# A change to a kernel

A Trainium2 kernel in Tile for eight cores. Each change is traced through the code before it is run; then its result is given, and at the end why.

## The inputs

From the reference program:

~~~python
kernel_name = 'mk_cond_resid_d2_seqx_r4_e79297'
~~~

The reference program's inputs, by name, type and shape, before any split over the cores:

~~~text
x: bfloat16 [128, 64, 256]
cond_2048: bfloat16 [128, 512]
L0_cond_W_in: bfloat16 [1024, 256]
L0_cond_W_conv: bfloat16 [512, 1, 4]
L0_cond_b_conv: bfloat16 [512]
L0_cond_ln_g: bfloat16 [512]
L0_cond_ln_b: bfloat16 [512]
L0_cond_W_xproj: bfloat16 [48, 512]
L0_cond_W_dt: bfloat16 [16, 16]
L0_cond_b_dt: bfloat16 [16]
L0_cond_A_log: bfloat16 [16]
L0_cond_D: bfloat16 [512]
L0_cond_W_out: bfloat16 [256, 512]
L1_cond_q_weight: bfloat16 [256, 256]
L1_cond_k_weight: bfloat16 [256, 256]
L1_cond_v_weight: bfloat16 [256, 256]
L1_cond_w_weight: bfloat16 [256, 256]
L1_cond_u_weight: bfloat16 [256, 256]
~~~

## The kernel

This version passes the check below. Parts that the changes do not touch are left out, as marked.

~~~python
from contextlib import ExitStack
import numpy as np
import concourse.bass as bass
from concourse import mybir
from concourse.act_funcs import IDENTITY_SAT15_5
from concourse.dve_ops import TENSOR_ADD_SAT
F32 = mybir.dt.float32
F16 = mybir.dt.float16
BF = mybir.dt.bfloat16
AF = mybir.ActivationFunctionType
ALU = mybir.AluOpType
AX = mybir.AxisListType
# ... lines 13 to 16 left out
def host_constants():
# ... lines 18 to 21 left out
    mask8 = np.broadcast_to(mask8, (128, 8, 16)).reshape(128, 128)
    selT = (tokt[:, None] == np.arange(16)[None, :]).astype(np.float32)
    mbn = (np.arange(128)[:, None] // 16 == np.arange(8)[None, :]).astype(np.float32)
    nsel = (np.arange(128)[:, None] % 16 == np.arange(16)[None, :]).astype(np.float32)
    par = (np.arange(128) // 16) % 4
    parm = (par[:, None] == np.arange(4)[None, :]).astype(np.float32)
    c32 = np.concatenate([mask8, selT, mbn, nsel, parm], 1).astype(np.float32)
# ... lines 29 to 50 left out
def kernel(tc, ins, outs):
# ... lines 52 to 54 left out
    V, S, T, G, Y = nc.vector, nc.scalar, nc.tensor, nc.gpsimd, nc.sync
# ... lines 56 to 60 left out
    scrX = nc.dram_tensor("x1scr", [16, 64, 256], F16)
    def row(name):
        return ins[name][:].rearrange("(o d) -> o d", o=1)
    es = ExitStack()
    P = es.enter_context(tc.tile_pool(name="persist", bufs=1))
    esS = ExitStack()
    PS = esS.enter_context(tc.tile_pool(name="scanp", bufs=1))
    esA = ExitStack()
    PA = esA.enter_context(tc.tile_pool(name="pha", bufs=1))
    k32 = P.tile([128, 172], F32, name="k32")
    k16 = P.tile([128, 1216], F16, name="k16")
    win = PA.tile([128, 8, 256], BF, name="win")
    wc = PA.tile([128, 4, 4], BF, name="wc")
    wv = ins["L0_cond_W_in"][:, :].rearrange("(c p) i -> p c i", p=128)
    G.dma_start(out=k16[:], in_=d16[:, :])
    Y.dma_start(out=win[:, 0:4], in_=wv[:, 0:4])
    S.dma_start(out=wc[:], in_=ins["L0_cond_W_conv"][:, :, :].rearrange("(c p) o k -> p c (o k)", p=128))
    xt = [[P.tile([128, 256], BF, name=f"xt{s}{k}") for k in range(4)] for s in range(2)]
    def load_x(eng, s, k):
        eng.dma_start(out=xt[s][k][:], in_=x[8 * s:8 * s + 8, 16 * k:16 * k + 16, :].rearrange("b t i -> t b i"))
    load_x(S, 0, 0)
    load_x(Y, 1, 0)
    temb = PA.tile([64, 512], BF, name="temb")
    S.dma_start(out=temb[:], in_=cond[:, :].unsqueeze(0).broadcast_to([4, 16, 512]))
    load_x(Y, 0, 1)
    bconv = PA.tile([128, 512], BF, name="bconv")
    G.dma_start(out=bconv[64:65, :], in_=row("L0_cond_b_conv"))
    load_x(Y, 1, 1)
    wx = PA.tile([48, 512], BF, name="wx")
    wx3 = PA.tile([16, 512], BF, name="wx3")
    wdt = PA.tile([16, 16], BF, name="wdt")
    G.dma_start(out=wx[:], in_=ins["L0_cond_W_xproj"][:, :])
    G.dma_start(out=wx3[:], in_=ins["L0_cond_W_xproj"][32:48, :])
    G.dma_start(out=wdt[:], in_=ins["L0_cond_W_dt"][:, :])
    lng = PA.tile([128, 512], BF, name="lng")
    lnb = PA.tile([128, 512], BF, name="lnb")
    Y.dma_start(out=lng[:], in_=row("L0_cond_ln_g").broadcast_to([128, 512]))
    Y.dma_start(out=lnb[:], in_=row("L0_cond_ln_b").broadcast_to([128, 512]))
    bdtA = PA.tile([128, 2, 16], BF, name="bdtA")
    G.dma_start(out=bdtA[:, 0, :], in_=row("L0_cond_b_dt").broadcast_to([128, 16]))
    G.dma_start(out=bdtA[:, 1, :], in_=row("L0_cond_A_log").broadcast_to([128, 16]))
    G.dma_start(out=k32[:], in_=d32[:, :])
    for k in range(2, 4):
        for s in range(2):
            load_x(Y, s, k)
    Y.dma_start(out=win[:, 4:8], in_=wv[:, 4:8])
    I16 = k16[:, 0:128]
    selt = k16[:, 128:640].rearrange("p (s f c) -> p s f c", s=2, f=2)
    cum = k16[0:4, 640:704]
    oh4 = k16[0:4, 704:1216]
    m8 = k32[:, 0:128].rearrange("p (b n) -> p b n", b=8)
    selT32 = k32[:, 128:144]
    mbn = k32[:, 144:152]
    nsel = k32[:, 152:168]
    parmask = k32[:, 168:172]
    Dcol = PA.tile([128, 4], BF, name="Dcol")
    G.dma_start(out=Dcol[:], in_=ins["L0_cond_D"][:].rearrange("(c p) -> p c", p=128))
    wo = PA.tile([128, 2, 512], BF, name="wo")
    wat = PA.tile([128, 5, 2, 256], BF, name="wat")
    for i, nm in enumerate(("q", "k", "v", "w", "u")):
        Y.dma_start(out=wat[:, i], in_=ins[f"L1_cond_{nm}_weight"][:, :].rearrange("(c p) i -> p c i", p=128))
    s12 = PA.tile([16, 512], BF, name="s12")
    Y.dma_start(out=s12[:], in_=cond[:, :])
    Y.dma_start(out=wo[:], in_=ins["L0_cond_W_out"][:, :].rearrange("(c p) i -> p c i", p=128))
    s1rep = P.tile([128, 2, 256], BF, name="s1rep")
    for s in range(2):
        Y.dma_start(out=s1rep[:, s, :], in_=cond[8 * s:8 * s + 8, 0:256].unsqueeze(0).broadcast_to([16, 8, 256]))
    ohrt = P.tile([128, 2, 512], F16, name="ohrt")
    V.memset(ohrt[:], 0.0)
    Y.dma_start(out=ohrt[0:16], in_=dohr[:, :].rearrange("p (r c) -> p r c", r=2))
    woT = P.tile([128, 4, 256], BF, name="woT")
    waT = P.tile([128, 5, 2, 256], BF, name="waT")
    qs = P.tile([128, 2, 16], F32, name="qs")
    vs = P.tile([128, 2, 16], F32, name="vs")
    wurep = P.tile([128, 8, 512], F16, name="wurep")
    qT = P.tile([128, 2, 2, 8, 64], F16, name="qT")
    km = P.tile([128, 2, 4, 2, 8, 64], F16, name="km")
    vsT = P.tile([128, 2, 2, 8, 64], F16, name="vsT")
    vd = P.tile([128, 16, 272], F16, name="vd")
    x1n = P.tile([128, 8, 256], F16, name="x1n")
    nhalf = P.tile([128, 2], F32, name="nhalf")
    V.memset(nhalf[:], -0.5)
    half = P.tile([128, 2], F32, name="half")
    V.memset(half[:], 0.5)
    zero16 = P.tile([128, 16], F32, name="zero16")
    V.memset(zero16[:], 0.0)
# ... lines 147 to 153 stand in the diff
    xn = [[PS.tile([128, 512], F16, name=f"xn{s}{k}") for k in range(4)] for s in range(2)]
    Sst = [[None] * 4 for s in range(2)]
    Cb = [[PS.tile([128, 16, 8], F16, name=f"Cb{s}{k}") for k in range(4)] for s in range(2)]
    a1T = [PS.tile([128, 16], F32, name=f"a1T{k}") for k in range(4)]
    Pc = [PS.tile([128, 16], F32, name=f"Pc{k}") for k in range(4)]
    iP = [PS.tile([128, 16], F32, name=f"iP{k}") for k in range(4)]
    Lp = [PS.tile([128, 2, 16], F32, name=f"Lp{k}") for k in range(4)]
    yg = [PS.tile([128, 4, 2, 128], F16, name=f"yg{k}") for k in range(4)]
    Irep = PS.tile([128, 128, 16], F16, name="Irep")
    bd = [PS.tile([128, 2, 16], F16, name=f"bd{k}") for k in range(4)]
    xT = PA.tile([128, 2, 2, 536], BF, name="xT")
    V.memset(xT[:, :, :, 0:24], 0.0)
    R = PA.tile([128, 512], F16, name="R")
    V.memset(R[:], 0.0)
    wcT = PA.tile([128, 2, 4, 512], BF, name="wcT")
    wgT = PA.tile([128, 2, 512], BF, name="wgT")
    wxT = PA.tile([128, 4, 48], F16, name="wxT")
    winT = PA.tile([128, 2, 512], BF, name="winT")
    cbc = PA.tile([128, 4, 512], BF, name="cbc")
# ... lines 173 to 178 stand in the diff
    for c in range(4):
        T.transpose(pw[:, c * 128:(c + 1) * 128], wc[:, c, :], Ibf[:])
    wcT4 = wk.tile([4, 512], F16, name="wcT4", bufs=1)
    V.tensor_copy(wcT4[:], pw[:])
    for lag in range(4):
        pb = ps.tile([128, 512], F32, name="xc")
        T.matmul(pb[:], lhsT=oh4[:, (3 - lag) * 128:(4 - lag) * 128], rhs=wcT4[:], start=True, stop=True)
        S.copy(cbc[:, lag, :], pb[:])
    pt = ps.tile([128, 2, 512], BF, name="tp", bufs=2)
    for c in range(4):
        for kc in range(2):
            T.transpose(pt[:, kc, c * 128:(c + 1) * 128], win[:, c, kc * 128:(kc + 1) * 128], Ibf[:])
    V.tensor_copy(winT[:], pt[:])
    for lag in range(4):
        V.tensor_tensor(out=wcT[:, :, lag, :], in0=winT[:], in1=cbc[:, lag:lag + 1, :].broadcast_to([128, 2, 512]), op=ALU.mult)
    def prep_x(k):
        for s in range(2):
            pt = ps.tile([128, 2, 128], BF, name="tp", bufs=2)
            for kc in range(2):
                T.transpose(pt[:, kc, :], xt[s][k][:, kc * 128:(kc + 1) * 128], Ibf[:])
            S.copy(xT[:, :, s, 24 + 128 * k:152 + 128 * k], pt[:])
    prep_x(0)
    pc = ps.tile([64, 512], F32, name="pp", bufs=1)
# ... lines 202 to 208 stand in the diff
            T.transpose(px[:, c, :], wx[:, c * 128:(c + 1) * 128], Ibf[0:48, 0:48])
        V.tensor_copy(wxT[:, :, 0:32], px[:, :, 0:32])
        pd = ps.tile([16, 16], BF, name="sm", bufs=1)
        T.transpose(pd[:], wdt[:], Ibf[0:16, 0:16])
        wdtT = wk.tile([16, 16], BF, name="wdtT", bufs=1)
        V.tensor_copy(wdtT[:], pd[:])
        pd2 = ps.tile([128, 4, 16], F32, name="sm", bufs=1)
        for c in range(4):
            T.matmul(pd2[:, c, :], lhsT=wx3[:, c * 128:(c + 1) * 128], rhs=wdtT[:], start=True, stop=True)
        V.tensor_copy(wxT[:, :, 32:48], pd2[:])
        pt = ps.tile([128, 2, 512], BF, name="tp", bufs=2)
        for c in range(4):
# ... lines 221 to 236 stand in the diff
            first = True
            for lag in range(4):
                for kc in range(2):
                    o = (16 * k + 3 - lag) * 8
                    T.matmul(xc[:], lhsT=xT[:, kc, s, o:o + 128], rhs=wcT[:, kc, lag, :], start=first, stop=False)
                    first = False
# ... lines 243 to 284 stand in the diff
        for s in range(2):
# ... lines 286 to 321 stand in the diff
            for q in range(nch):
                r = slice(q * w, (q + 1) * w)
                eng.tensor_tensor(out=sv[:, r], in0=Irep[:, r], in1=bd[k][:, s, :].unsqueeze(1).broadcast_to([128, w, 16]), op=ALU.mult)
    def gates(s):
        for c in range(4):
            pg = ps.tile([128, 512], F32, name="xc")
            for kc in range(2):
# ... lines 329 to 346 stand in the diff
            T.transpose(pt[:, d, c * 128:(c + 1) * 128], wo[:, c, d * 128:(d + 1) * 128], Ibf[:])
    S.copy(woT[:], pt[:])
    wsq = wk.tile([128, 5, 512], BF, name="wsq", bufs=1)
    for i in range(5):
        pt = ps.tile([128, 2, 256], BF, name="tp", bufs=2)
        for c in range(2):
            for kc in range(2):
                T.transpose(pt[:, kc, c * 128:(c + 1) * 128], wat[:, i, c, kc * 128:(kc + 1) * 128], Ibf[:])
        S.copy(waT[:, i], pt[:])
        wf = waT[:, i].rearrange("p k o -> p (k o)")
        V.tensor_tensor(out=wsq[:, i], in0=wf, in1=wf, op=ALU.mult)
    psq = ps.tile([128, 4, 16], BF, name="tp", bufs=2)
    for c in range(4):
        T.transpose(psq[:, c, :], s12[:, c * 128:(c + 1) * 128], Ibf[0:16, 0:16])
    sT = wk.tile([128, 4, 16], F32, name="sT", bufs=1)
    S.copy(sT[:], psq[:])
    sq = wk.tile([128, 4, 16], BF, name="sq", bufs=1)
    V.tensor_tensor(out=sq[:], in0=sT[:], in1=sT[:], op=ALU.mult)
    pdc = ps.tile([128, 5, 2, 16], F32, name="tp", bufs=2)
    for i in range(5):
        for oc in range(2):
            for kc in range(2):
                T.matmul(pdc[:, i, oc, :], lhsT=wsq[:, i, kc * 256 + oc * 128:kc * 256 + oc * 128 + 128],
# ... lines 370 to 379 stand in the diff
    V.scalar_tensor_tensor(out=qf, in0=dc[:, 0, :], scalar=0.25, in1=dc[:, 1, :], op0=ALU.mult, op1=ALU.mult)
    V.tensor_tensor(out=vf, in0=dc[:, 2, :], in1=sT[:, 2:4, :].rearrange("p a b -> p (a b)"), op=ALU.mult)
    dcw = wk.tile([128, 4, 16], F16, name="dcw", bufs=1)
    V.tensor_copy(dcw[:], dc[:, 3:5, :].rearrange("p a (b c) -> p (a b) c", b=2))
    pwu = ps.tile([16, 4, 128], F16, name="tp", bufs=2)
    for j in range(4):
        T.transpose(pwu[:, j, :], dcw[:, j, :], I16)
    wu16 = wk.tile([16, 512], F16, name="wu16", bufs=1)
    V.tensor_copy(wu16[:], pwu[:].rearrange("p a b -> p (a b)"))
    Y.dma_start(out=scr[:, :], in_=wu16[:])
    sc4 = scr[:, :].rearrange("(p two) i -> two p i", two=2)
    for h in range(2):
# ... lines 392 to 521 stand in the diff
                    T.matmul(pv[64 * l:64 * l + 64, b], lhsT=xlT[:, kc, s, 4 * g + b, :], rhs=wvl[kc][:, :, l, :],
                             start=(kc == 0), stop=(kc == 1), skip_group_check=True, tile_position=(0, 64 * l))
# ... lines 524 to 549 stand in the diff
    obuf = [PO.tile([128, 256], BF, name=f"obuf{p}") for p in range(8)]
    every = [PO.tile([128, 8, 256], BF, name=f"every{p}") for p in range(8)]
    cc = es.enter_context(tc.collective(replica_groups=[list(range(8))], shared_outs=[e[:] for e in every], sems=8))
# ... lines 553 to 562 stand in the diff
                for r in range(2):
# ... lines 564 to 588 stand in the diff
                T.matmul(po[64 * b2:64 * b2 + 64, j], lhsT=pT[:, j, 64 * b2:64 * b2 + 64], rhs=vd[:, 2 * p + b2, j * 34:j * 34 + 34],
                         start=True, stop=True, skip_group_check=True, tile_position=(0, 64 * b2))
        rc = wb.tile([128, 8, 2], F32, name="rc")
# ... lines 592 to 606 stand in the diff
        for oc in range(2):
# ... lines 608 to 629 stand in the diff
~~~

## The check

Each version is built for the chip and then run in the instruction-level simulator with its race detector on. The run must end, and the outputs must be finite and agree with the reference within bounds. A version can fail by a data race, a semaphore race, a deadlock, NaN or inf, wrong values, a read of memory that it has not written, or a refusal by the build. The simulator fills memory that was never written with NaN and refuses most reads of bytes that still belong to an earlier tile. Tile gives a tile its slot at its first write; tiles of one tag take their slots in the order in which the code first writes them, while other ready work may be reordered; a deadlock over slots is found when the kernel is built.

## Change 1, to the kernel above

~~~diff
--- before.py
+++ after.py
@@ -147,7 +147,7 @@
     xlT = P.tile([128, 2, 2, 8, 64], F16, name="xlT")
     mTs = [P.tile([128, 128], F16, name=f"mT{i}") for i in range(2)]
     for m in mTs:
-        V.memset(m[:], 0.0)
+        G.memset(m[:], 0.0)
     gT = PS.tile([128, 4, 2, 512], F16, name="gT")
     xnT = PS.tile([128, 4, 2, 512], F16, name="xnT")
     diagD = PS.tile([128, 4, 128], F16, name="diagD")
@@ -173,6 +173,7 @@
     psA_es = ExitStack()
     ps = psA_es.enter_context(tc.tile_pool(name="psA", bufs=4, space=PSUM))
     wk = esA.enter_context(tc.tile_pool(name="wkA", bufs=3))
+    man = es.enter_context(tc.manual_schedule(engines={mybir.EngineType.PE, mybir.EngineType.Activation, mybir.EngineType.DVE}))
     Ibf = P.tile([128, 128], BF, name="Ibf")
     V.tensor_copy(Ibf[:], I16)
     pw = ps.tile([4, 512], BF, name="sm", bufs=1)
@@ -202,7 +203,6 @@
     T.matmul(pc[:], lhsT=cum, rhs=wcT4[:], start=True, stop=True)
     V.tensor_tensor(out=R[0:64, :], in0=pc[:], in1=temb[:], op=ALU.mult)
     V.tensor_copy(R[64:65, :], bconv[64:65, :])
-    prep_x(1)
     def prep_misc():
         px = ps.tile([128, 4, 48], BF, name="sm", bufs=1)
         for c in range(4):
@@ -221,16 +221,8 @@
             for kc in range(2):
                 T.transpose(pt[:, kc, c * 128:(c + 1) * 128], win[:, 4 + c, kc * 128:(kc + 1) * 128], Ibf[:])
         S.copy(wgT[:], pt[:])
-    negA = PA.tile([128, 16], F32, name="negA")
-    S.activation(negA[:], bdtA[:, 1, :], AF.Tanh)
-    V.tensor_scalar(out=negA[:], in0=negA[:], scalar1=-0.01, scalar2=None, op0=ALU.mult)
-    G.tensor_copy(Irep[:], I16.unsqueeze(2).broadcast_to([128, 128, 16]))
-    Dc32 = wk.tile([128, 4], F32, name="Dc32", bufs=1)
-    G.tensor_copy(Dc32[:], Dcol[:])
-    mvs, rss, xss, pps = {}, {}, {}, {}
+    mvs, rss, xss, pps, sss, sts = {}, {}, {}, {}, {}, {}
     def conv(k):
-        mv = mvs[k] = wk.tile([128, 2, 2], F32, name="mv")
-        rs = rss[k] = wk.tile([128, 2], F32, name="rs")
         xss[k] = []
         for s in range(2):
             xc = ps.tile([128, 512], F32, name="xc")
@@ -243,42 +235,56 @@
             T.matmul(xc[:], lhsT=selt[:, s, min(k, 1), :], rhs=R[:], start=False, stop=True)
             xs = wk.tile([128, 512], F16, name="xs", bufs=6)
             S.activation(xs[:], xc[:], AF.Silu)
+            xss[k].append(xs)
+    def bn(k):
+        mv = mvs[k] = wk.tile([128, 2, 2], F32, name="mv")
+        rs = rss[k] = wk.tile([128, 2], F32, name="rs")
+        for s in range(2):
             st = wk.tile([128, 6], F32, name="st")
-            V.bn_stats(st[:], xs[:])
+            V.bn_stats(st[:], xss[k][s][:])
             V.bn_aggr(mv[:, s, :], st[:])
-            xss[k].append(xs)
         ve = wk.tile([128, 2], F32, name="ve")
         V.tensor_scalar(out=ve[:], in0=mv[:, :, 1], scalar1=1e-5, scalar2=None, op0=ALU.add)
         G.tensor_tensor(out=rs[:], in0=ve[:], in1=nhalf[:], op=ALU.pow)
-    def normalize(k):
+    def nrm(k):
         mv, rs = mvs[k], rss[k]
-        ss = wk.tile([128, 2], F32, name="ss")
-        pp = ps.tile([128, 2, 48], F32, name="pp", bufs=1)
-        for s in range(2):
-            xq = xn[s][k]
+        for s in range(2):
             xh = wk.tile([128, 512], F16, name="xh", bufs=3)
             V.tensor_scalar(out=xh[:], in0=xss[k][s][:], scalar1=mv[:, s, 0:1], scalar2=rs[:, s:s + 1], op0=ALU.subtract, op1=ALU.mult)
-            (V if k == 0 else G).tensor_tensor(out=xh[:], in0=xh[:], in1=lng[:], op=ALU.mult)
-            V.tensor_tensor(out=xq[:], in0=xh[:], in1=lnb[:], op=ALU.add)
+            V.tensor_tensor(out=xh[:], in0=xh[:], in1=lng[:], op=ALU.mult)
+            V.tensor_tensor(out=xn[s][k][:], in0=xh[:], in1=lnb[:], op=ALU.add)
+    def sqr(k):
+        ss = sss[k] = wk.tile([128, 2], F32, name="ss")
+        for s in range(2):
             junk = wk.tile([128, 512], F16, name="junk", bufs=2)
-            S.activation(junk[:], xq[:], AF.Square, accum_out=ss[:, s:s + 1])
+            S.activation(junk[:], xn[s][k][:], AF.Square, accum_out=ss[:, s:s + 1])
+    def tr(k):
+        for s in range(2):
             ptx = ps.tile([128, 4, 128], F16, name="tp", bufs=2)
             for c in range(4):
-                T.transpose(ptx[:, c, :], xq[:, c * 128:(c + 1) * 128], I16)
+                T.transpose(ptx[:, c, :], xn[s][k][:, c * 128:(c + 1) * 128], I16)
             S.copy(xnT[:, :, s, k * 128:(k + 1) * 128], ptx[:])
+    def xp(k):
+        pp = ps.tile([128, 2, 48], F32, name="pp", bufs=1)
+        for s in range(2):
             for c in range(4):
                 T.matmul(pp[:, s, :], lhsT=xnT[:, c, s, k * 128:(k + 1) * 128], rhs=wxT[:, c, :], start=(c == 0), stop=(c == 3))
         nm = wk.tile([128, 2], F32, name="nm")
-        V.tensor_scalar(out=nm[:], in0=ss[:], scalar1=1.0, scalar2=None, op0=ALU.min)
+        V.tensor_scalar(out=nm[:], in0=sss[k][:], scalar1=1.0, scalar2=None, op0=ALU.min)
         G.tensor_tensor(out=nm[:], in0=nm[:], in1=half[:], op=ALU.pow)
         pc = wk.tile([128, 2, 48], F32, name="pc")
         V.tensor_copy(pc[:], pp[:])
         a = wk.tile([128, 2, 16], F32, name="a")
         V.tensor_tensor(out=a[:], in0=pc[:, :, 32:48], in1=bdtA[:, 0:1, :].broadcast_to([128, 2, 16]), op=ALU.add)
         S.activation(a[:], a[:], AF.Tanh)
-        pps[k] = (pc, nm, a)
-    def coefs(k):
-        pp, nm, a = pps[k]
+        Ecs = []
+        for s in range(2):
+            Ec = wk.tile([128, 8, 16], F16, name="Ec", bufs=4)
+            V.tensor_tensor(out=Ec[:], in0=pc[:, s, 16:32].unsqueeze(1).broadcast_to([128, 8, 16]), in1=m8, op=ALU.mult)
+            Ecs.append(Ec)
+        pps[k] = (pc, nm, a, Ecs)
+    def c1(k):
+        pp, nm, a, Ecs = pps[k]
         V.tensor_tensor(out=a[:], in0=a[:], in1=negA[:].unsqueeze(1).broadcast_to([128, 2, 16]), op=ALU.mult)
         V.tensor_scalar(out=a[:], in0=a[:], scalar1=1.0, scalar2=None, op0=ALU.add)
         pa = ps.tile([128, 2, 16], F32, name="sm", bufs=1)
@@ -286,36 +292,36 @@
             Ea = wk.tile([128, 8, 16], F32, name="Ea")
             V.tensor_tensor(out=Ea[:], in0=m8, in1=a[:, s, :].unsqueeze(1).broadcast_to([128, 8, 16]), op=ALU.mult)
             T.matmul(pa[:, s, :], lhsT=Ea[:].rearrange("p b n -> p (b n)"), rhs=selT32, start=True, stop=True)
-        V.tensor_copy(a1T[k][:], pa[:, 1, :])
-        V.tensor_tensor_scan(out=Pc[k][:], data0=pa[:, 0, :], data1=zero16[:], initial=(1.0 if k == 0 else Pc[k - 1][:, 15:16]),
-                             op0=ALU.mult, op1=ALU.add)
-        V.reciprocal(iP[k][:], Pc[k][:])
-        V.tensor_scalar(out=Lp[k][:, 0, :], in0=iP[k][:], scalar1=10.0, scalar2=None, op0=ALU.mult)
-        V.tensor_scalar(out=Lp[k][:, 1, :], in0=iP[k][:], scalar1=-10.0, scalar2=None, op0=ALU.mult)
-        Fi = wk.tile([128, 16, 8], F32, name="Fi")
-        V.tensor_tensor(out=Fi[:], in0=iP[k][:].unsqueeze(2).broadcast_to([128, 16, 8]), in1=mbn.unsqueeze(1).broadcast_to([128, 16, 8]), op=ALU.mult)
-        pit = ps.tile([128, 16], F32, name="sm", bufs=1)
-        T.matmul(pit[:], lhsT=Fi[:].rearrange("p t b -> p (t b)"), rhs=nsel, start=True, stop=True)
+        sts[k] = pa
+        pcbs = []
+        for s in range(2):
+            pcb = ps.tile([128, 16, 8], F16, name="tp", bufs=2)
+            T.transpose(pcb[:].rearrange("p t b -> p (t b)"), Ecs[s][:].rearrange("p b n -> p (b n)"), I16)
+            pcbs.append(pcb)
         bd32 = wk.tile([128, 2, 16], F32, name="bd32")
         V.tensor_tensor(out=bd32[:], in0=pp[:, :, 0:16], in1=nm[:].unsqueeze(2).broadcast_to([128, 2, 16]), op=ALU.mult)
         ra = wk.tile([128, 16], F32, name="ra")
         V.reciprocal(ra[:], a[:, 1, :])
         V.scalar_tensor_tensor(out=bd[k][:, 1, :], in0=bd32[:, 1, :], scalar=1.55, in1=ra[:], op0=ALU.mult, op1=ALU.mult)
+        V.tensor_scalar(out=Cb[1][k][:], in0=pcbs[1][:], scalar1=1.0 / 1.55, scalar2=None, op0=ALU.mult)
+        V.tensor_copy(a1T[k][:], pa[:, 1, :])
+        V.tensor_tensor_scan(out=Pc[k][:], data0=pa[:, 0, :], data1=zero16[:], initial=(1.0 if k == 0 else Pc[k - 1][:, 15:16]),
+                             op0=ALU.mult, op1=ALU.add)
+        V.reciprocal(iP[k][:], Pc[k][:])
+        Fi = wk.tile([128, 16, 8], F32, name="Fi")
+        V.tensor_tensor(out=Fi[:], in0=iP[k][:].unsqueeze(2).broadcast_to([128, 16, 8]), in1=mbn.unsqueeze(1).broadcast_to([128, 16, 8]), op=ALU.mult)
+        V.tensor_scalar(out=Lp[k][:, 0, :], in0=iP[k][:], scalar1=10.0, scalar2=None, op0=ALU.mult)
+        V.tensor_scalar(out=Lp[k][:, 1, :], in0=iP[k][:], scalar1=-10.0, scalar2=None, op0=ALU.mult)
+        V.tensor_tensor(out=Cb[0][k][:], in0=pcbs[0][:], in1=Pc[k][:].unsqueeze(2).broadcast_to([128, 16, 8]), op=ALU.mult)
+        sts[k] = (Fi, bd32)
+    def c2(k):
+        Fi, bd32 = sts[k]
+        pit = ps.tile([128, 16], F32, name="sm", bufs=1)
+        T.matmul(pit[:], lhsT=Fi[:].rearrange("p t b -> p (t b)"), rhs=nsel, start=True, stop=True)
         V.tensor_tensor(out=bd[k][:, 0, :], in0=bd32[:, 0, :], in1=pit[:], op=ALU.mult)
-        if k < 2:
-            build(k, V)
-        for s in range(2):
-            Ec = wk.tile([128, 8, 16], F16, name="Ec")
-            V.tensor_tensor(out=Ec[:], in0=pp[:, s, 16:32].unsqueeze(1).broadcast_to([128, 8, 16]), in1=m8, op=ALU.mult)
-            pcb = ps.tile([128, 16, 8], F16, name="tp", bufs=2)
-            T.transpose(pcb[:].rearrange("p t b -> p (t b)"), Ec[:].rearrange("p b n -> p (b n)"), I16)
-            if s == 0:
-                V.tensor_tensor(out=Cb[s][k][:], in0=pcb[:], in1=Pc[k][:].unsqueeze(2).broadcast_to([128, 16, 8]), op=ALU.mult)
-            else:
-                V.tensor_scalar(out=Cb[s][k][:], in0=pcb[:], scalar1=1.0 / 1.55, scalar2=None, op0=ALU.mult)
     def build(k, eng):
         for s in (1, 0):
-            Sst[s][k] = PS.tile([128, 16, 128], F16, name=f"S{s}", bufs=2)
+            Sst[s][k] = PS.tile([128, 16, 128], F16, name=f"S{s}", bufs=4)
             sv = Sst[s][k][:].rearrange("p t (b n) -> p (t b) n", n=16)
             nch = 4 if eng is G else 1
             w = 128 // nch
@@ -329,18 +335,46 @@
                 T.matmul(pg[:], lhsT=wgT[:, kc, c * 128:(c + 1) * 128], rhs=xT[:, kc, s, 24:536], start=(kc == 0), stop=(kc == 1))
             S.activation(gT[:, c, s, :], pg[:], AF.Silu)
     conv(0)
+    prep_x(1)
     prep_misc()
-    normalize(0)
+    negA = PA.tile([128, 16], F32, name="negA")
+    S.activation(negA[:], bdtA[:, 1, :], AF.Tanh)
+    V.tensor_scalar(out=negA[:], in0=negA[:], scalar1=-0.01, scalar2=None, op0=ALU.mult)
+    G.tensor_copy(Irep[:], I16.unsqueeze(2).broadcast_to([128, 128, 16]))
+    Dc32 = wk.tile([128, 4], F32, name="Dc32", bufs=1)
+    G.tensor_copy(Dc32[:], Dcol[:])
+    conv(1)
+    bn(0)
+    nrm(0)
     prep_x(2)
-    conv(1)
-    coefs(0)
+    bn(1)
+    tr(0)
+    sqr(0)
+    conv(2)
+    nrm(1)
+    xp(0)
     prep_x(3)
-    normalize(1)
-    conv(2)
-    coefs(1)
-    normalize(2)
+    tr(1)
+    sqr(1)
+    c1(0)
     conv(3)
-    coefs(2)
+    bn(2)
+    nrm(2)
+    c2(0)
+    xp(1)
+    gates(0)
+    tr(2)
+    bn(3)
+    sqr(2)
+    c1(1)
+    gates(1)
+    nrm(3)
+    build(0, V)
+    c2(1)
+    xp(2)
+    tr(3)
+    sqr(3)
+    c1(2)
     pt = ps.tile([128, 4, 256], BF, name="tp", bufs=2)
     for c in range(2):
         for d in range(4):
@@ -370,10 +404,11 @@
                          rhs=sq[:, (0 if i < 3 else 2) + kc, :], start=(kc == 0), stop=(kc == 1))
     dc = wk.tile([128, 5, 32], F32, name="dc", bufs=1)
     V.tensor_scalar(out=dc[:], in0=pdc[:].rearrange("p a b c -> p a (b c)"), scalar1=1e-8, scalar2=None, op0=ALU.add)
-    gates(0)
-    normalize(3)
-    gates(1)
-    coefs(3)
+    build(1, V)
+    c2(2)
+    xp(3)
+    c1(3)
+    c2(3)
     S.activation(dc[:], dc[:], AF.Sqrt)
     V.reciprocal(dc[:], dc[:])
     qf, vf = qs[:].rearrange("p a b -> p (a b)"), vs[:].rearrange("p a b -> p (a b)")
@@ -392,130 +427,180 @@
         Y.dma_start(out=wurep[64 * h:64 * h + 64], in_=sc4[h:h + 1].broadcast_to([64, 8, 512]))
     for c in range(4):
         V.tensor_scalar(out=diagD[:, c], in0=I16, scalar1=Dc32[:, c:c + 1], scalar2=None, op0=ALU.mult)
-    G.memset(vd[:], 0.0)
     vd5 = vd[:].rearrange("p b (j l d) -> p b j l d", l=2, d=17)
-    for l in range(2):
-        G.memset(vd5[64 * l:64 * l + 64, :, :, l, 16:17], 1.0)
     psA_es.close()
     psS_es = ExitStack()
     ps = psS_es.enter_context(tc.tile_pool(name="psS", bufs=2, space=PSUM, reuse_waits="tile"))
     esA.close()
     wkS = esS.enter_context(tc.tile_pool(name="wkS", bufs=2, reuse_waits="tile"))
-    st_ = {"g": None, "w": [None, None], "y": None}
-    def scan(k):
-        for tt in range(16):
-            t = 16 * k + tt
-            cs = slice(tt * 8, tt * 8 + 8)
-            v0 = ps.tile([128, 512], F32, name="v0")
+    zt, vt, gs, ws, ys = {}, {}, {}, {}, {}
+    pend = []
+    def p_v(t):
+        if t < 64:
+            k, tt = divmod(t, 16)
+            v0 = vt[t] = ps.tile([128, 512], F32, name="v0", bufs=2)
             T.matmul(v0[:], lhsT=Sst[0][k][:, tt, :], rhs=xn[0][k][:], start=True, stop=True)
-            g = wkS.tile([128, 512], F16, name="g", bufs=6)
-            l1, l0 = Lp[k][:, 0, tt:tt + 1], Lp[k][:, 1, tt:tt + 1]
-            if t == 0:
-                V.tensor_scalar(out=g[:], in0=v0[:], scalar1=l1, scalar2=l0, op0=ALU.min, op1=ALU.max)
-            else:
-                V.custom_op(TENSOR_ADD_SAT, out=g[:], in0=st_["g"][:], in1=v0[:], s0=l1, s1=l0)
-            st_["g"] = g
-            ws = []
-            for hf in range(2):
-                z1 = ps.tile([128, 256], F32, name="z", bufs=3)
-                T.matmul(z1[:], lhsT=Sst[1][k][:, tt, :], rhs=xn[1][k][:, hf * 256:(hf + 1) * 256], start=True, stop=(t == 0))
-                if t:
-                    T.matmul(z1[:], lhsT=I16, rhs=st_["w"][hf][:], start=False, stop=True)
-                w = wkS.tile([128, 256], F16, name=f"w{hf}", bufs=6)
-                S.activation(w[:], z1[:], IDENTITY_SAT15_5, scale=a1T[k][:, tt:tt + 1])
-                ws.append(w)
-            st_["w"] = ws
-            if t:
-                emit_y(*st_["py"])
-            st_["py"] = (k, tt, g, ws)
-            yield
-    def emit_y(k, tt, g, ws):
+    def p_z(t, hf):
+        if t < 64:
+            k, tt = divmod(t, 16)
+            z = zt[t, hf] = ps.tile([128, 256], F32, name="z", bufs=3)
+            T.matmul(z[:], lhsT=Sst[1][k][:, tt, :], rhs=xn[1][k][:, hf * 256:(hf + 1) * 256], start=True, stop=(t == 0))
+    def p_w(t, hf):
+        k, tt = divmod(t, 16)
+        z = zt.pop((t, hf))
+        if t:
+            T.matmul(z[:], lhsT=I16, rhs=ws[t - 1, hf][:], start=False, stop=True)
+        w = ws[t, hf] = wkS.tile([128, 256], F16, name=f"w{hf}", bufs=5)
+        S.activation(w[:], z[:], IDENTITY_SAT15_5, scale=a1T[k][:, tt:tt + 1])
+    def p_g(t):
+        k, tt = divmod(t, 16)
+        v0 = vt.pop(t)
+        g = gs[t] = wkS.tile([128, 512], F16, name="g", bufs=5)
+        l1, l0 = Lp[k][:, 0, tt:tt + 1], Lp[k][:, 1, tt:tt + 1]
+        if t == 0:
+            V.tensor_scalar(out=g[:], in0=v0[:], scalar1=l1, scalar2=l0, op0=ALU.min, op1=ALU.max)
+        else:
+            V.custom_op(TENSOR_ADD_SAT, out=g[:], in0=gs[t - 1][:], in1=v0[:], s0=l1, s1=l0)
+    def p_y(t):
+        k, tt = divmod(t, 16)
         if tt % 8 == 0:
-            y = st_["y"] = ps.tile([128, 4, 2, 64], F32, name="y", bufs=1)
+            y = ys[0] = ps.tile([128, 4, 2, 64], F32, name="y", bufs=2)
             for c in range(4):
                 T.matmul(y[:, c], lhsT=diagD[:, c, :], rhs=xnT[:, c, :, k * 128 + tt * 8:k * 128 + tt * 8 + 64],
                          start=(c == 0), stop=False, skip_group_check=True)
-        y = st_["y"]
+        y = ys[0]
         q8 = (tt % 8) * 8
         for s in range(2):
             for c in range(4):
-                src = g[:, c * 128:(c + 1) * 128] if s == 0 else ws[c // 2][:, (c % 2) * 128:(c % 2) * 128 + 128]
+                src = gs[t][:, c * 128:(c + 1) * 128] if s == 0 else ws[t, c // 2][:, (c % 2) * 128:(c % 2) * 128 + 128]
                 T.matmul(y[:, c, s, q8:q8 + 8], lhsT=src, rhs=Cb[s][k][:, tt, :],
                          start=False, stop=(tt % 8 == 7), skip_group_check=True)
         if tt % 8 == 7:
+            pend.append((k, tt, y))
+    def p_yg():
+        if pend:
+            k, tt, y = pend.pop()
             o = (tt - 7) * 8
             V.tensor_tensor(out=yg[k][:, :, :, o:o + 64], in0=y[:], in1=gT[:, :, :, k * 128 + o:k * 128 + o + 64], op=ALU.mult)
-    spare = [("wk", 2), ("v0", 2), ("z", 3), ("y", 1), ("wk", 2), ("v0", 2), ("z", 3), ("z", 3)]
-    turn = [0]
-    def scratch(k, shape, dt):
-        if k < 3:
-            return ps.tile(shape, dt, name="wk", bufs=2)
-        turn[0] += 1
-        nm, nb = spare[turn[0] % 8]
-        return ps.tile(shape, dt, name=nm, bufs=nb)
-    def pre_attn(k):
-        tw = slice(16 * k, 16 * k + 16)
-        mv = wkS.tile([128, 2, 2], F32, name="mv")
-        rs = wkS.tile([128, 2], F32, name="rs")
-        xms = []
-        E = G if k < 3 else V
-        for s in range(2):
-            px = scratch(k, [128, 256], F32)
+    wvl = [waT[:, 2, kc, :].rearrange("p (j l d) -> p j l d", l=2, d=16) for kc in range(2)]
+    class Pre:
+        def __init__(self, k):
+            self.k, self.tw = k, slice(16 * k, 16 * k + 16)
+            self.mv = wkS.tile([128, 2, 2], F32, name="mv")
+            self.rs = wkS.tile([128, 2], F32, name="rs")
+            self.px, self.x1, self.xm, self.xl, self.pt, self.pq = {}, {}, {}, {}, {}, {}
+            self.bank = ("wk", 1)
+        def scratch(self, shape, dt):
+            return ps.tile(shape, dt, name=self.bank[0], bufs=self.bank[1])
+        def wout(self, s):
+            px = self.px[s] = self.scratch([128, 256], F32)
             for c in range(4):
-                T.matmul(px[:], lhsT=yg[k][:, c, s, :], rhs=woT[:, c, :], start=(c == 0), stop=(c == 3))
-            x1 = wkS.tile([128, 256], F16, name="x1", bufs=3)
-            V.tensor_tensor(out=x1[:], in0=px[:], in1=xt[s][k][:], op=ALU.add)
-            Y.dma_start(out=scrX[8 * s:8 * s + 8, tw, :].rearrange("b t i -> t b i"), in_=x1[:])
-            xm = wkS.tile([128, 256], F16, name="xm", bufs=3)
-            E.tensor_tensor(out=xm[:], in0=x1[:], in1=s1rep[:, s, :], op=ALU.mult)
-            yield
+                T.matmul(px[:], lhsT=yg[self.k][:, c, s, :], rhs=woT[:, c, :], start=(c == 0), stop=(c == 3))
+        def resid(self, s):
+            x1 = self.x1[s] = wkS.tile([128, 256], F16, name="x1", bufs=3)
+            V.tensor_tensor(out=x1[:], in0=self.px[s][:], in1=xt[s][self.k][:], op=ALU.add)
+            Y.dma_start(out=scrX[8 * s:8 * s + 8, self.tw, :].rearrange("b t i -> t b i"), in_=x1[:])
+            xm = self.xm[s] = wkS.tile([128, 256], F16, name="xm", bufs=3)
+            V.tensor_tensor(out=xm[:], in0=x1[:], in1=s1rep[:, s, :], op=ALU.mult)
+        def stats(self, s):
+            mv, rs = self.mv, self.rs
             st = wkS.tile([128, 6], F32, name="st")
-            V.bn_stats(st[:], xm[:])
+            V.bn_stats(st[:], self.xm[s][:])
             V.bn_aggr(mv[:, s, :], st[:])
             V.tensor_scalar(out=rs[:, s:s + 1], in0=mv[:, s, 1:2], scalar1=1e-5, scalar2=None, op0=ALU.add)
             G.tensor_tensor(out=rs[:, s:s + 1], in0=rs[:, s:s + 1], in1=nhalf[:, 0:1], op=ALU.pow)
-            xms.append(xm)
-            yield
-        def proj(i, s):
-            pq = scratch(k, [128, 2, 128], F32)
+        def norm(self, s):
+            xl = self.xl[s] = wkS.tile([128, 256], F16, name="xl")
+            V.tensor_scalar(out=xl[:], in0=self.xm[s][:], scalar1=self.mv[:, s, 0:1], scalar2=self.rs[:, s:s + 1], op0=ALU.subtract, op1=ALU.mult)
+        def trans(self, s):
+            pt = self.pt[s] = self.scratch([128, 2, 128], F16)
+            for kc in range(2):
+                T.transpose(pt[:, kc, :], self.xl[s][:, kc * 128:(kc + 1) * 128], I16)
+        def copyT(self, s, eng=None):
+            for kc in range(2):
+                o, i = xlT[:, kc, s, :, self.tw].rearrange("p b t -> p t b"), self.pt[s][:, kc, :].rearrange("p (t b) -> p t b", b=8)
+                (S.copy if eng is None else eng.tensor_copy)(o, i)
+        def proj(self, i, s):
+            pq = self.scratch([128, 2, 128], F32)
             for oc in range(2):
                 for kc in range(2):
-                    T.matmul(pq[:, oc, :], lhsT=waT[:, i, kc, oc * 128:oc * 128 + 128], rhs=xlT[:, kc, s, :, tw], start=(kc == 0), stop=(kc == 1))
-            return pq[:].rearrange("p o (b t) -> p o b t", t=16)
-        def dst(buf, s):
-            return buf[:, :, s, :, tw]
-        def bc(v, s):
-            return v[:, :, 8 * s:8 * s + 8].unsqueeze(3).broadcast_to([128, 2, 8, 16])
-        for s in range(2):
-            xl = wkS.tile([128, 256], F16, name="xl")
-            V.tensor_scalar(out=xl[:], in0=xms[s][:], scalar1=mv[:, s, 0:1], scalar2=rs[:, s:s + 1], op0=ALU.subtract, op1=ALU.mult)
-            pt = scratch(k, [128, 2, 128], F16)
-            for kc in range(2):
-                T.transpose(pt[:, kc, :], xl[:, kc * 128:(kc + 1) * 128], I16)
-            for kc in range(2):
-                (V.tensor_copy if k == 3 and kc else S.copy)(xlT[:, kc, s, :, tw].rearrange("p b t -> p t b"), pt[:, kc, :].rearrange("p (t b) -> p t b", b=8))
-            yield
-            V.tensor_tensor(out=dst(qT, s), in0=proj(0, s), in1=bc(qs, s), op=ALU.mult)
-            yield
-            pk = proj(1, s)
-            if k < 3:
-                kk = wkS.tile([128, 2, 8, 16], F16, name="kk", bufs=2)
-                S.copy(kk[:], pk)
-                for pr in range(4):
-                    G.tensor_scalar(out=km[:, :, pr, s, :, tw], in0=kk[:], scalar1=parmask[:, pr:pr + 1], scalar2=None, op0=ALU.mult)
-            else:
-                for pr in range(4):
-                    if pr < 2:
-                        S.activation(km[:, :, pr, s, :, tw], pk, AF.Copy, scale=parmask[:, pr:pr + 1])
-                    else:
-                        V.tensor_scalar(out=km[:, :, pr, s, :, tw], in0=pk, scalar1=parmask[:, pr:pr + 1], scalar2=None, op0=ALU.mult)
-            yield
-        for s in range(2):
-            V.tensor_tensor(out=dst(vsT, s), in0=proj(2, s), in1=bc(vs, s), op=ALU.mult)
-            yield
-    wvl = [waT[:, 2, kc, :].rearrange("p (j l d) -> p j l d", l=2, d=16) for kc in range(2)]
-    def values(s, g):
-        pv = scratch(3, [128, 4, 8, 16], F32)
+                    T.matmul(pq[:, oc, :], lhsT=waT[:, i, kc, oc * 128:oc * 128 + 128], rhs=xlT[:, kc, s, :, self.tw], start=(kc == 0), stop=(kc == 1))
+            self.pq[i, s] = pq[:].rearrange("p o (b t) -> p o b t", t=16)
+        def dst(self, buf, s):
+            return buf[:, :, s, :, self.tw]
+        def scaled(self, buf, i, v, s):
+            V.tensor_tensor(out=self.dst(buf, s), in0=self.pq[i, s], in1=v[:, :, 8 * s:8 * s + 8].unsqueeze(3).broadcast_to([128, 2, 8, 16]), op=ALU.mult)
+        def keys(self, s):
+            kk = wkS.tile([128, 2, 8, 16], F16, name="kk", bufs=2)
+            S.copy(kk[:], self.pq[1, s])
+            for pr in range(4):
+                G.tensor_scalar(out=km[:, :, pr, s, :, self.tw], in0=kk[:], scalar1=parmask[:, pr:pr + 1], scalar2=None, op0=ALU.mult)
+        def keys_fast(self, s):
+            for pr in range(4):
+                if pr % 2:
+                    S.activation(km[:, :, pr, s, :, self.tw], self.pq[1, s], AF.Copy, scale=parmask[:, pr:pr + 1])
+                else:
+                    V.tensor_scalar(out=km[:, :, pr, s, :, self.tw], in0=self.pq[1, s], scalar1=parmask[:, pr:pr + 1], scalar2=None, op0=ALU.mult)
+        def background(self):
+            n = None
+            a, b = 0, 1
+            return [
+                (lambda: self.wout(a), n, n),
+                (lambda: self.wout(b), lambda: self.resid(a), n),
+                (n, lambda: self.resid(b), n),
+                (n, lambda: self.stats(a), n),
+                (n, lambda: self.stats(b), n),
+                (n, n, n),
+                (n, lambda: self.norm(a), n),
+                (lambda: self.trans(a), lambda: self.norm(b), n),
+                (lambda: self.trans(b), n, lambda: self.copyT(a)),
+                (lambda: self.proj(0, a), n, lambda: self.copyT(b)),
+                (lambda: self.proj(1, a), lambda: self.scaled(qT, 0, qs, a), n),
+                (lambda: self.proj(0, b), n, lambda: self.keys(a)),
+                (lambda: self.proj(1, b), lambda: self.scaled(qT, 0, qs, b), n),
+                (lambda: self.proj(2, a), n, lambda: self.keys(b)),
+                (lambda: self.proj(2, b), lambda: self.scaled(vsT, 2, vs, a), n),
+                (n, lambda: self.scaled(vsT, 2, vs, b), n),
+            ]
+    build(2, G)
+    build(3, G)
+    G.memset(vd[:], 0.0)
+    for l in range(2):
+        G.memset(vd5[64 * l:64 * l + 64, :, :, l, 16:17], 1.0)
+    def run(f):
+        if f is not None:
+            f()
+    p_v(0)
+    p_z(0, 0)
+    p_z(0, 1)
+    bg = None
+    for t in range(64):
+        k, tt = divmod(t, 16)
+        if tt == 1 and k:
+            bg = Pre(k - 1).background()
+        pe_f, dve_f, act_f = bg[(tt - 1) % 16] if bg else (None, None, None)
+        p_w(t, 0)
+        p_v(t + 1)
+        run(act_f)
+        p_w(t, 1)
+        p_z(t + 1, 0)
+        run(dve_f)
+        p_yg()
+        p_g(t)
+        if t:
+            p_y(t - 1)
+        p_z(t + 1, 1)
+        run(pe_f)
+        if tt == 0:
+            bg = None
+    run(bg[15][1])
+    p_y(63)
+    dum = wkS.tile([128, 1], F32, name="dum", bufs=1)
+    S.activation(dum[:], ws[63, 1][:, 0:1], AF.Exp)
+    p_yg()
+    def values(s, g, bank):
+        pre.bank = bank
+        pv = pre.scratch([128, 4, 8, 16], F32)
         for b in range(4):
             for l in range(2):
                 for kc in range(2):
@@ -524,26 +609,44 @@
         o = 8 * s + 4 * g
         for l in range(2):
             r = slice(64 * l, 64 * l + 64)
-            (S.copy if l else V.tensor_copy)(vd5[r, o:o + 4, :, l, 0:16], pv[r])
-    for k in range(4):
-        if k in (1, 2):
-            build(k + 1, G)
-        bg = pre_attn(k - 1) if k else iter(())
-        for i, _ in enumerate(scan(k)):
-            if i:
-                next(bg, None)
-        for _ in bg:
-            pass
-    emit_y(*st_["py"])
-    dum = wkS.tile([128, 1], F32, name="dum", bufs=1)
-    S.activation(dum[:], st_["w"][1][:, 0:1], AF.Exp)
-    for _ in pre_attn(3):
-        pass
+            (S.copy if l or s else V.tensor_copy)(vd5[r, o:o + 4, :, l, 0:16], pv[r])
+    pre = Pre(3)
+    V2, Z3, Y2, W1 = ("v0", 2), ("z", 3), ("y", 2), ("wk", 1)
     for s in range(2):
-        for g in range(2):
-            values(s, g)
+        pre.bank = V2
+        pre.wout(s)
+        pre.resid(s)
+        pre.stats(s)
+    pre.bank = Z3
+    for s in range(2):
+        pre.norm(s)
+        pre.trans(s)
+    pre.copyT(0)
+    pre.copyT(1, V)
+    pre.proj(0, 0)
+    pre.scaled(qT, 0, qs, 0)
+    pre.bank = Y2
+    pre.proj(1, 0)
+    pre.keys_fast(0)
+    pre.proj(0, 1)
+    pre.bank = W1
+    pre.proj(1, 1)
+    pre.scaled(qT, 0, qs, 1)
+    pre.keys_fast(1)
+    values(0, 0, Z3)
+    values(0, 1, Z3)
     for p in range(8):
         Y.dma_start(out=x1n[:, p, :], in_=scrX[2 * p:2 * p + 2, :, :].rearrange("b t c -> (b t) c"))
+    def late_a():
+        pre.bank = Y2
+        for s in range(2):
+            pre.proj(2, s)
+            pre.scaled(vsT, 2, vs, s)
+    def late_b():
+        values(1, 0, Z3)
+        values(1, 1, W1)
+    late_a()
+    late_b()
     psS_es.close()
     esS.close()
     PO = es.enter_context(tc.tile_pool(name="outp", bufs=1, reuse_waits="tile"))
@@ -553,10 +656,12 @@
     ps = es.enter_context(tc.tile_pool(name="psB", bufs=1, space=PSUM, reuse_waits="tile"))
     wb = es.enter_context(tc.tile_pool(name="wkB", bufs=2, reuse_waits="tile"))
     ov = out[:, :, :].rearrange("b t i -> (b t) i").rearrange("(r p q) c -> p q r c", r=8, p=8)
-    pes, ons, pos = {}, {}, {}
-    def att1(p):
+    pes, ons, scs, pms, pts, pots = {}, {}, {}, {}, {}, {}
+    def a_s(p):
+        if p > 7:
+            return
         s, bb = p // 4, 2 * (p % 4)
-        sc = ps.tile([128, 2, 512], F32, name="sc", bufs=2)
+        sc = scs[p] = ps.tile([128, 2, 512], F32, name="sc", bufs=2)
         scv = sc[:].rearrange("p r (o h k) -> p r o h k", o=2, h=4)
         for oc in range(2):
             for b2 in range(2):
@@ -564,25 +669,39 @@
                     T.matmul(scv[64 * b2:64 * b2 + 64, r, oc], lhsT=qT[64 * r:64 * r + 64, oc, s, bb + b2, :],
                              rhs=km[64 * r:64 * r + 64, oc, :, s, bb + b2, :], start=(oc == 0), stop=False,
                              skip_group_check=True, tile_position=(64 * r, 64 * b2))
-        mx = wb.tile([128, 16], F16, name="mx")
+        mx = pms[p] = wb.tile([128, 16], F16, name="mx")
         V.reduce_max(mx[:].rearrange("p (r c) -> p r c", r=2), sc[:].rearrange("p r (c k) -> p r c k", k=64), axis=AX.X)
-        pm = ps.tile([16, 128], F16, name="pm")
+    def a_pm(p):
+        if p > 7:
+            return
+        mx = pms[p]
+        pm = pms[p] = ps.tile([16, 128], F16, name="pm")
         T.transpose(pm[:], mx[:], I16)
-        mT = mTs[p % 2]
-        S.mul(mT[0:16, :], pm[:], -1.0)
-        for r in range(2):
-            T.matmul(sc[:, r, :], lhsT=mT[:], rhs=ohrt[:, r, :], start=False, stop=True, skip_group_check=True)
-        pe = pes[p] = wb.tile([128, 2, 2, 2, 128], F16, name="pe")
-        S.activation(pe[:].rearrange("p r o h c -> p r (o h c)"), sc[:], AF.Exp)
-    def att2(p):
+    def a_mt(p):
+        if p < 8:
+            S.mul(mTs[p % 2][0:16, :], pms[p][:], -1.0)
+    def a_sub(p):
+        if p < 8:
+            for r in range(2):
+                T.matmul(scs[p][:, r, :], lhsT=mTs[p % 2][:], rhs=ohrt[:, r, :], start=False, stop=True, skip_group_check=True)
+    def a_exp(p):
+        if p < 8:
+            pe = pes[p] = wb.tile([128, 2, 2, 2, 128], F16, name="pe")
+            S.activation(pe[:].rearrange("p r o h c -> p r (o h c)"), scs[p][:], AF.Exp)
+    def a_pt(p):
         pe = pes[p]
         ppt = ps.tile([128, 8, 128], F16, name="tp")
         for oc in range(2):
             for r in range(2):
                 for h in range(2):
                     T.transpose(ppt[:, oc * 4 + r * 2 + h, :], pe[:, r, oc, h, :], I16)
+        pts[p] = ppt
+    def a_ptc(p):
         pT = wb.tile([128, 8, 128], F16, name="pT")
-        S.copy(pT[:], ppt[:])
+        S.copy(pT[:], pts[p][:])
+        pts[p] = pT
+    def a_av(p):
+        pT = pts[p]
         po = ps.tile([128, 8, 2, 17], F32, name="po")
         for j in range(8):
             for b2 in range(2):
@@ -592,15 +711,21 @@
         V.reciprocal(rc[:], po[:, :, :, 16])
         on = ons[p] = wb.tile([128, 8, 2, 16], F16, name="on")
         V.tensor_tensor(out=on[:], in0=po[:, :, :, 0:16], in1=rc[:].unsqueeze(3).broadcast_to([128, 8, 2, 16]), op=ALU.mult)
-    def att3(p):
-        s, bb = p // 4, 2 * (p % 4)
+    def a_pot(p):
+        if p < 0:
+            return
         pot = ps.tile([128, 2, 128], F16, name="mm")
         onf = ons[p][:].rearrange("p j l d -> p (j l d)")
         for oc in range(2):
             T.transpose(pot[:, oc, :], onf[:, oc * 128:(oc + 1) * 128], I16)
-        oT = wb.tile([128, 2, 128], F16, name="oT")
+        oT = pots[p] = wb.tile([128, 2, 128], F16, name="oT")
         V.tensor_tensor(out=oT[:].rearrange("p o (b t) -> p o b t", b=2), in0=pot[:].rearrange("p o (b t) -> p o b t", b=2),
                         in1=vs[:, :, 2 * p:2 * p + 2].unsqueeze(3).broadcast_to([128, 2, 2, 64]), op=ALU.mult)
+    def a_pf(p):
+        if p < 0:
+            return
+        s, bb = p // 4, 2 * (p % 4)
+        oT = pots[p]
         pf = ps.tile([128, 2, 256], F32, name="mm")
         for oc in range(2):
             T.matmul(pf[:, 1, :], lhsT=vsT[:, oc, s, bb:bb + 2, :].rearrange("p b t -> p (b t)"), rhs=waT[:, 4, oc, :], start=(oc == 0), stop=(oc == 1))
@@ -608,22 +733,32 @@
             T.matmul(pf[:, 0, :], lhsT=oT[:, oc, :], rhs=waT[:, 3, oc, :], start=(oc == 0), stop=(oc == 1))
         fo = wb.tile([128, 2, 256], F16, name="fo")
         V.tensor_tensor(out=fo[:], in0=pf[:], in1=wurep[:, p, :].rearrange("p (a o) -> p a o", a=2), op=ALU.mult)
-        E = V if p == 7 else G
         f2 = wb.tile([128, 256], F16, name="f2")
-        E.tensor_tensor(out=f2[:], in0=fo[:, 0, :], in1=x1n[:, p, :], op=ALU.add)
-        E.tensor_tensor(out=obuf[p][:], in0=f2[:], in1=fo[:, 1, :], op=ALU.add)
+        V.tensor_tensor(out=f2[:], in0=fo[:, 0, :], in1=x1n[:, p, :], op=ALU.add)
+        V.tensor_tensor(out=obuf[p][:], in0=f2[:], in1=fo[:, 1, :], op=ALU.add)
+        send(p)
     def send(p):
         inc = cc.remote_dma_broadcast_einops(every[p][:], obuf[p][:], remote_sem=cc.sems[p], repeat="R p f -> S p R f")
         cc.wait_inc(cc.sems[p], inc, acquire=[every[p][:]])
         Y.dma_start(out=ov[p], in_=every[p][:])
-    att1(0)
-    for p in range(8):
-        if p < 7:
-            att1(p + 1)
-        att2(p)
-        if p:
-            att3(p - 1)
-            send(p - 1)
-    att3(7)
-    send(7)
+    a_s(0)
+    a_s(1)
+    a_pm(0)
+    a_mt(0)
+    a_sub(0)
+    a_exp(0)
+    a_pm(1)
+    for i in range(8):
+        a_pt(i)
+        a_mt(i + 1)
+        a_sub(i + 1)
+        a_ptc(i)
+        a_pot(i - 1)
+        a_s(i + 2)
+        a_pf(i - 1)
+        a_av(i)
+        a_pm(i + 2)
+        a_exp(i + 1)
+    a_pot(7)
+    a_pf(7)
     es.close()
~~~

### Trace

1. The diff, in order.
 - `mTs` memset moves from V to G.
 - `tc.manual_schedule` is entered for PE, Activation and DVE.
 - `prep_x(1)` and the `negA`/`Irep`/`Dc32` block move.
 - `conv` splits into `conv`/`bn`; `normalize` into `nrm`/`sqr`/`tr`/`xp`; `coefs` into `c1`/`c2`. `Ec` gets 4 buffers and `S{s}` goes from 2 to 4.
 - `gates`, `build` and the call order are rewritten.
 - The scan becomes `p_v`, `p_z`, `p_w`, `p_g`, `p_y`, `p_yg`. `y` goes to 2 banks, `wk` to 1, and `g`/`w` to 5 buffers.
 - `pre_attn` becomes `class Pre` with a 16-entry list. The tail uses named banks.
 - Attention becomes `a_s` … `a_pf`, and `send` is called from `a_pf`.

2. PSUM banks. Phase A: `sm` 1, `xc` 4, `tp` 2, `pp` 1 = 8. Phase S: `v0` 2, `z` 3, `y` 2, `wk` 1 = 8. Phase B: `sc` is 4 KiB × 2 = 4 banks, plus `pm`, `tp`, `po`, `mm` = 8. The Trainium skill gives 8 banks, so all three fit.

3. SBUF during phase A, bytes per partition, small tiles rounded to 32.
 - Persist: k32 704, k16 2432, xt 4096, s1rep 1024, ohrt 2048, woT 2048, waT 5120, qs/vs 256, wurep 8192, qT 4096, km 16384, vsT 4096, vd 8704, x1n 4096, constants 128, xlT 4096, mTs 512, Ibf 256 = 68288.
 - scanp: gT 8192, xnT 8192, diagD 1024, xn 8192, Cb 2048, the small scan columns 1280, yg 8192, Irep 4096, bd 256, and S now 8 × 4096 = 32768; total 74240.
 - pha: 18592 up to s12 and wo, then xT 4288, R 1024, wcT 8192, wgT 2048, wxT 384, winT 2048, cbc 4096, negA 64 = 40736.
 - wkA: xs 6144, wsq 5120, xh 3072, junk 2048, Ea and Fi 1536 each, pc 1152, Ec 1024, wcT4 and wu16 1024 each, the rest 2752 = 26432.
 - Sum 209696. The skill's SBUF page leaves 224 − 16, about 208 KiB. It fits with about 3,100 to spare, on the printed tiles. The scan pool, about 16 KiB, takes the place of 67 KB released by `esA.close()`.

4. Can the fixed order of three engines deadlock over slots? It can if a tag's new tile is first written before the last reader of the tile it displaces appears in the code. Phase A, tag by tag:
 - `xs` 6: conv(0), conv(1), conv(2) fill it; conv(3) displaces k=0, whose readers bn(0) and nrm(0) come earlier.
 - `mv`/`rs` 3: bn(3) displaces k=0, after nrm(0).
 - `ss`: sqr(3) follows xp(0).
 - `pc`, `nm`, `a`: the order is xp0, c1(0), xp1, c1(1), xp2, c1(2), xp3.
 - `Ec` 4: two per k, read by c1(k) before the xp after next.
 - `Fi`, `bd32`: c1(k) to c2(k), at most two live.
 - `sm` 1: `pa` is read entirely inside c1, whose scan precedes c2's `pit`.
 - `tp` 2: both `pcb` tiles are live in c1 and consumed there, with no third `tp` between.
 - `pp` 1: the multiply into `R` ends the first, and `V.tensor_copy(pc[:], pp[:])` ends each in xp.
 No cycle arises here.

5. Is anything read before it is written after the reorder? conv(1) reads xT columns 128 to 280; prep_x(0) and prep_x(1) cover 24 to 280, and the rest of the halo is earlier. conv(3) and `gates(0)` follow prep_x(3). `negA` is written before c1(0). `bd[k][:, 1]` comes from c1(k), `bd[k][:, 0]` from c2(k); build(0, V) follows c2(0), build(1, V) follows c2(1), and build(2, G), build(3, G) follow c2(3). `Pc[k-1]` is ready since c1 runs in order. `diagD` is written before the scan. `Irep` is written by G before build. All covered.

6. Scan by hand. t=0: `p_w(0,0)` consumes z(0,0); v0(1) takes slot 2; z(1,0) takes the third z slot; `p_g(0)` reads v0(0); z(1,1) displaces z(0,0), already read by ACT. In general z(t+1,0) displaces z(t−1,1), and v0(t+1) displaces v0(t−1); both readers are earlier. `p_y(t-1)` reads g and w of t−1, one behind with 5 buffers.
 `y`: p_y(7) appends in t=8; p_yg pops in t=9 before p_y(8) opens bank 2; the third `y` opens at t=17, after that read. At t=63 the guards `if t < 64` stop p_v(64) and p_z(64). Then p_y(63) and p_yg finish the last eight.

7. Does `wk` with one bank break the background list? At t=17 index 0 runs `wout(a)` after p_yg has written the second half of `yg[0]`. Within a trip the order is act_f, dve_f, pe_f. Index 1: resid(a) then wout(b). Index 8: copyT(a) then trans(b). Index 9: copyT(b) then proj(0,a). Index 10: scaled(qT,a) then proj(1,a). Index 11: keys(a) then proj(0,b). Index 13: keys(b) then proj(2,a). Index 14: scaled(vsT,a) then proj(2,b). Index 15 runs at the next tt=0, since (0−1)%16 = 15, before `bg = None`; for k=2 it is `run(bg[15][1])` after the loop. Each bank is read before it is rewritten.

8. Tail. `v0` holds px(0), px(1). `z` holds two transposes and proj(0,0). `y` holds proj(1,0), proj(0,1). `wk` holds proj(1,1). `values(0,…)` on `z` comes after copyT and scaled. late_a and late_b follow the consumers of y, z and wk. `keys_fast` has ACT and DVE reading one bank. The skill says such reads collide, but they are accesses to one tile, which Tile serializes per bank. `vd` is zeroed and given ones by G before any `values` writes into it. x1n loads follow every scrX store in code order.

9. Attention. `sc` 2: a_s(2) in i=0 displaces sc(0), whose last reader a_exp(0) is in the prologue; for i=5, a_s(7) follows a_exp(5) from i=4. `pm` 1: a_mt(i+1) precedes a_pm(i+2). `mx` 2: mx(i) was read by a_pm(i). `pe` 2, `tp`, `po`: alternate write and read. `mm` 1: pot is read into oT before pf is written, and fo reads pf before the next pot. `mTs[p%2]` rows 0–15 are rewritten two trips later, after a_sub; rows 16–127 keep G's zeros. i=7: the guards skip a_mt(8), a_sub(8), a_s(9), a_pm(9), a_exp(8), then a_pot(7), a_pf(7) close. The accumulate onto `sc` keeps its flags, and the two live `sc` tiles have separate banks. Values stay finite and equal; only engines changed for f2, obuf and lng.

10. Collective. `send(p)` follows the obuf write in a_pf for p=0..7, on the same semaphores `cc.sems[p]` and destinations, each used once. No new increment is shared.

11. Weighing. The riskiest new access is the single `wk` bank under fixed engine order, closed by running `act_f` and `dve_f` ahead of `run(pe_f)`. The remaining doubt is the SBUF margin of about 3,100 bytes. No fault was found; the forecast is a pass.

Verdict before the run: it passes the check (chance of passing: 85 in 100).

### Result

The version passed the check.

## Why change 1 passed

A near version read memory that it had not written, or went out of bounds:

~~~text
concourse.bass_interp.WorkerFailure: Worker process crashed during simulation: 1 (exit code 1), 2 (exit code 1), 3 (exit code 1), 4 (exit code 1), 5 (exit code 1), 6 (exit code 1), 7 (exit code 1), 8 (exit code 1)
Worker 1 raised RuntimeError: Attempt to read data for sbuf tensor vsT_170 (id: 39) accessed memory that's partially uninitialized
(The other workers' errors are in this exception's `raised`, and on stderr.)
~~~

From that version to this one:

~~~diff
--- before.py
+++ after.py
@@ -594,4 +594,5 @@
         if tt == 0:
             bg = None
+    run(bg[15][1])
     p_y(63)
     dum = wkS.tile([128, 1], F32, name="dum", bufs=1)
~~~

The place where this version could most easily have broken is the last entry of the background list. `background()` returns 16 entries and the loop picks `bg[(tt - 1) % 16]`. A `Pre` installed at `tt == 1` therefore runs entries 0 to 14 up to `tt == 15`, and entry 15 only at the next `tt == 0`. `Pre(0)` gets that trip at t=32 and `Pre(1)` at t=48. `Pre(2)`, installed at t=49, has reached only entry 14 at t=63, where the loop ends.

Entry 15 is `self.scaled(vsT, 2, vs, b)`, which for `Pre(2)` is the only write of `vsT[:, :, 1, :, 32:48]`. The added `run(bg[15][1])` issues it. `bg` still holds that list, because it is cleared only at `tt == 0`, and the projection left by entry 14 in `wk` is still there.

The near version lacks this one line, and its message names `vsT_170` as partially uninitialized. The reader is likely the `lhsT=vsT[:, oc, s, bb:bb + 2, :]` matmul in `a_pf(4)`, the first with s=1; the message does not name it. The rule, that bytes must be written before they are read, comes from the check and the message.

The trace in hindsight. The forecast was right. Step 7 decided it: it worked out that (0−1)%16 = 15, so the last entry runs one trip late, and it closed `Pre(2)` with `run(bg[15][1])`. Step 11 ranks the single `wk` bank as the riskiest access; the near version's failure shows that the undrained entry was a real risk too. Step 1 overstates the diff where it says that `gates` and `build` are rewritten: the diff leaves `gates` as it was and in `build` only raises `S{s}` from 2 to 4 buffers. Step 9's list of engine changes is incomplete: the `xm` multiply also moves from G to V for the first three blocks. Nothing in the forecast rests on either. Step 3's total recounts to 209696, on printed tiles only. The pass settles step 11's doubt about space, and that the build finds no slot deadlock in this order. Step 8's serializing of ACT and DVE reads of one bank under `manual_schedule` rests on Tile's general rule; the simulator pass is no proof for the chip there.

To carry over. When work is spread over loop trips by an offset index such as `(tt - 1) % 16`, run the final block by hand and find the line that executes the entry left over after the last trip, naming the buffer slice only that entry writes.
